# A change to a kernel

A Trainium2 kernel in raw Bass. Each change is traced through the code before it is run; then its result is given, and at the end why.

## The inputs

From the reference program:

~~~python
kernel_name = 'mk_recurrent_d1_jaxref_r8_e8dd9a'
~~~

The reference program's inputs, by name, type and shape:

~~~text
L0_attn_x: float32 [2, 2048, 128]
L0_attn_time_decay: float32 [16, 1]
L0_attn_time_first: float32 [16, 1]
L0_attn_time_mix: float32 [1, 1, 128]
L0_attn_Wk: float32 [128, 128]
L0_attn_Wv: float32 [128, 128]
L0_attn_Wr: float32 [128, 128]
L0_attn_Wo: float32 [128, 128]
L0_ffn_Wg: float32 [128, 8]
L0_ffn_bg: float32 [8]
L0_ffn_W1: float32 [8, 128, 512]
L0_ffn_b1: float32 [8, 512]
L0_ffn_W2: float32 [8, 512, 128]
L0_ffn_b2: float32 [8, 128]
~~~

## The kernel

This version passes the check below. Parts that the changes do not touch are left out, as marked.

~~~python
from contextlib import ExitStack
import concourse.bass as bass
from concourse import mybir
F32 = mybir.dt.float32
BF16 = mybir.dt.bfloat16
F16 = mybir.dt.float16
I32 = mybir.dt.int32
ALU = mybir.AluOpType
ACT = mybir.ActivationFunctionType
AX = mybir.AxisListType
P = 128
BATCH, T = 2, 2048
TOK = BATCH * T
NT = TOK // P
BLK = 512
TPB = BLK // P
NB = TOK // BLK
NBB = NB // BATCH
HEADS = 16
HEAD = P // HEADS
E = 8
HID = 512
HC = HID // P
RING = 8
OUT_RING = 8
HELD = 16
SLOTS = NT + E - 1
TURNS = -(-SLOTS // RING)
NS = TURNS * RING
GROUP = 8
PROJECT_AFTER = 6
PROJECT_EVERY = 4
SPARE = NS * P
XLOADS = 8
STAT = 6
LN_EPS = 1e-5
K_EPS = 1e-16
K_CLAMP = 60.0
INV_AFTER = 2 * NBB
EARLY = 3 * NBB
LATE = BATCH * 3 * NBB - EARLY
EXP_AFTER = 9
WARM_UP = 46
TAYLOR = 9
SMALL_DECAY = 0.5
ROUND = 12582912.0
HALF_STEP = 127.0 / 256.0
BQ = E * HC
BK = 3 * BQ
class Steps:
    def __init__(self, eng, sem):
        self.eng, self.sem, self.n = eng, sem, 0
    def link(self, ins, meanwhile=None):
        ins.then_inc(self.sem, 1)
        self.n = self.n + 1
        if meanwhile:
            meanwhile()
        self.eng.wait_ge(self.sem, self.n)
class Picks:
    def __init__(self, eng, name, table, top):
        self.eng, self.name, self.table, self.top = eng, name, table, top
        self.regs, self.vals = [], []
    def fetch_for(self, n):
        if n % GROUP or n >= NS:
            return
        m = n // GROUP
        if m >= 2:
            for r in self.regs[m - 2]:
                self.eng.free_register(r)
        regs = [self.eng.alloc_register(f"{self.name}_{n + i}") for i in range(GROUP)]
        self.eng.load(regs, self.table[0:1, n:n + GROUP])
        self.regs.append(regs)
        self.vals += [self.eng.snap(r, donate=True, min_val=0, max_val=self.top) for r in regs]
    def of(self, n):
        return self.vals[n]
def mixture_kernel(nc, x, time_decay, time_first, time_mix, Wk, Wv, Wr, Wo, Wg, bg, W1, b1, W2, b2, out):
    ctx = ExitStack()
    with ctx:
        def sb(name, shape, dt=F32):
            return ctx.enter_context(nc.sbuf_tensor(name, shape, dt))
        def bank(name):
            return ctx.enter_context(nc.psum_tensor(name, [P, BLK], F32))
        def sem(name):
            return ctx.enter_context(nc.semaphore(name))
        xn_rows = nc.dram_tensor("xn_rows", [TOK, P], F32).ap()
        g_rows = nc.dram_tensor("g_rows", [TOK + SPARE, P], F32).ap()
# ... lines 87 to 92 left out
        kT = sb("kT", [P, TOK])
        vT = sb("vT", [P, TOK])
        rT = sb("rT", [P, TOK])
# ... lines 96 to 124 left out
        ef = sb("ef", [P, 1])
        ident = sb("ident", [P, P])
# ... lines 127 to 131 left out
        keep = sb("keep", [P, NB])
# ... lines 133 to 141 left out
        first = sb("first", [P, E])
# ... lines 143 to 173 left out
        pad_f = sb("pad_f", [P, NS])
        gidx = sb("gidx", [P, NT], I32)
        sidx = sb("sidx", [P, NS], I32)
        lgT_f = lgT[:, :, :].rearrange("p b t -> p (b t)")
        ecmp, match, rcmp = (lgT_f[:, m * NS * E:m * NS * E + n * E].rearrange("p (n e) -> p n e", e=E)
                             for m, n in enumerate((NS, NS, NT)))
        esum = sb("esum", [P, NS])
        etab = sb("etab", [P, NS], I32)
        xg = [sb(f"xg{j}", [P, P]) for j in range(RING)]
        xgT = sb("xgT", [P, HELD, P])
        w1e = [sb(f"w1e{j}", [P, HID]) for j in range(2)]
        gout = [sb(f"gout{j}", [P, P]) for j in range(OUT_RING)]
        z = sb("z", [P, 2, BLK + 1])
        zk, zkv = z[:, 0, :], z[:, 1, :]
        ohhi_f = ohhi_hidif[:, :, :, :].rearrange("p a n s -> p (a n s)").bitcast(F32)
        hidT = [ohhi_f[:, m * HID:(m + 1) * HID] for m in range(2)]
        xnT_f = xnT[:, :, :].rearrange("p b t -> p (b t)")
        rw = [xnT_f[:, m * BLK:(m + 1) * BLK] for m in range(2)]
        ohlo_f = ohlo[:, :, :].rearrange("p n s -> p (n s)").bitcast(F32)
        den, rden, num, signum = (ohlo_f[:, m * BLK:(m + 1) * BLK] for m in range(4))
        psX, psH0, psH1, psT0, psT1, psY, psS, psG = [bank(f"ps{i}") for i in range(8)]
        psH, psT = [psH0, psH1], [psT0, psT1]
        psXg, psYe = [psX, psT0], [psY, psT1]
        psK = [psY, psH0, psH1]
        psL = [psH0, psH1]
        psB = [psG, psS]
        psR, psW = psX, psY
        ld_x = [sem(f"ld_x{j}") for j in range(XLOADS)]
        ld_proj = sem("ld_proj")
        ld_small = sem("ld_small")
        ld_w1 = sem("ld_w1")
        ld_w2 = sem("ld_w2")
        ld_dec = sem("ld_dec")
        ld_bias = sem("ld_bias")
        bias_clear = sem("bias_clear")
        ones_ready = sem("ones_ready")
        consts = sem("consts")
        pool_step = sem("pool_step")
        dve_step = sem("dve_step")
        act_step = sem("act_step")
        bias_ready = sem("bias_ready")
# ... lines 215 to 242 left out
        idx_ready = sem("idx_ready")
        experts_ready = sem("experts_ready")
        kvr_ps = sem("kvr_ps")
        kvr_out = sem("kvr_out")
        gathered = [sem(f"gathered{j}") for j in range(RING)]
        scattered = [sem(f"scattered{j}") for j in range(OUT_RING)]
        xgT_ps = sem("xgT_ps")
        layer1_in = sem("layer1_in")
        w1e_in = [sem(f"w1e_in{m}") for m in range(2)]
        b1T_ps = sem("b1T_ps")
        b1T_ready = sem("b1T_ready")
        hid_ps = sem("hid_ps")
        hid_ready = sem("hid_ready")
        y_ps = sem("y_ps")
        g_ready = sem("g_ready")
        k_capped = sem("k_capped")
        kef_ready = sem("kef_ready")
        k_ready = sem("k_ready")
        rw_ready = sem("rw_ready")
        s_ps = sem("s_ps")
        s_ready = sem("s_ready")
        g_loaded = [sem(f"g_loaded{c}") for c in range(NB)]
        gated = sem("gated")
        prod_ready = sem("prod_ready")
        out_dve = sem("out_dve")
        stored = sem("stored")
        NCONST = 17
        KVR = [(w, c) for b in range(BATCH) for w in range(3) for c in range(b * NBB, (b + 1) * NBB)]
        AFTER_KVR = {pair: m + 1 for m, pair in enumerate(KVR)}
        bank_of = lambda m: psK[m % 3] if m < EARLY else psG
        x_v = x.rearrange("b (n p) d -> p (b n) d", p=P)
        out_v = out.rearrange("b (n p) d -> p (b n) d", p=P)
        xn_v = xn_rows.rearrange("(n p) d -> p n d", p=P)
        g_v = g_rows[0:TOK, :].rearrange("(n p) d -> p n d", p=P)
        HALF = HN = NT // 2
        block = ctx.enter_context(nc.Block())
        @block.sync
        def _(sp):
            for j in range(XLOADS):
                tiles = slice(j * NT // XLOADS, (j + 1) * NT // XLOADS)
                sp.dma_start(x_sb[:, tiles, :], x_v[:, tiles, :]).then_inc(ld_x[j], 16)
            for t, w in enumerate((Wk, Wv, Wr, Wo)):
                sp.dma_start(wnat[:, t, :], w).then_inc(ld_proj, 16)
            sp.wait_ge(bias_clear, 1)
# ... lines 287 to 311 left out
            for j in range(OUT_RING):
                sp.wait_ge(scattered[j], 16 * len(range(j, SLOTS, OUT_RING)))
            sp.wait_ge(rw_ready, NB)
            for c in range(NB):
                tiles = slice(c * TPB, (c + 1) * TPB)
# ... lines 317 to 323 left out
        def _(pool):
# ... lines 325 to 329 left out
            g.affine_select(out=ident[:, :], in_=ident[:, :], compare_op=ALU.not_equal, fill=1.0, base=0,
                            pattern=[[-1, P]], channel_multiplier=1).then_inc(consts, 1)
            g.memset(bgp[:, :], 0.0)
            g.memset(b2_nat[:, :], 0.0).then_inc(bias_clear, 1)
            step.link(g.memset(wgpad[:, :, :], 0.0))
            step.link(g.memset(before_q[:, :], 0.0))
            g.affine_select(out=before_q[:, :], in_=before_q[:, :], compare_op=ALU.is_gt, fill=-1.0 / P, base=0,
                            pattern=[[1, P]], channel_multiplier=-1).then_inc(consts, 1)
            g.memset(ones_q[:, :], 1.0 / P).then_inc(consts, 1)
            step.link(g.memset(keep[:, :], 1.0))
            g.memset(keep[:, :].rearrange("p (b k) -> p b k", b=BATCH)[:, :, 0], 0.0).then_inc(consts, 1)
            g.memset(all_on[:, :], 1.0).then_inc(consts, 1)
            g.memset(xnT[:, :, 0], 0.0).then_inc(consts, 1)
            for n in range(1, TAYLOR + 1):
                last = g.memset(minus_over_n[:, n - 1:n], -1.0 / n)
            last.then_inc(consts, 1)
            g.iota(first[:, :], pattern=[[-1, E]], base=E, channel_multiplier=0,
                   allow_small_or_imprecise_dtypes=True).then_inc(consts, 1)
            step.link(g.iota(iota_f[:, :], pattern=[[1, P]], base=0, channel_multiplier=0,
                             allow_small_or_imprecise_dtypes=True))
            g.tensor_scalar(iota_q[:, :], iota_f[:, :], -1.0 / P, None, ALU.mult).then_inc(consts, 1)
            step.link(g.iota(iota_s[:, :], pattern=[[1, NS]], base=0, channel_multiplier=0,
                             allow_small_or_imprecise_dtypes=True))
            g.tensor_copy(iota_sh[:, :], iota_s[:, 0:NT]).then_inc(consts, 1)
            g.iota(place_e[:, :], pattern=[[1, E]], base=1, channel_multiplier=0,
                   allow_small_or_imprecise_dtypes=True).then_inc(consts, 1)
            g.iota(ranks_e[:, :], pattern=[[-1, E]], base=E - 1, channel_multiplier=0,
                   allow_small_or_imprecise_dtypes=True).then_inc(consts, 1)
            step.link(g.iota(row_at[:, :], pattern=[[P, NT]], base=0, channel_multiplier=1,
                             allow_small_or_imprecise_dtypes=True))
            g.tensor_scalar(row_at[:, :], row_at[:, :], 1.0 / P, None, ALU.mult).then_inc(consts, 1)
            g.memset(rexp[:, :], -1.0).then_inc(consts, 1)
            g.memset(tok1[:, :], 0.0).then_inc(consts, 1)
            step.link(g.iota(tokc[:, :], pattern=[[P, NT]], base=-TOK // 2, channel_multiplier=1,
                             allow_small_or_imprecise_dtypes=True))
            g.tensor_copy(tokc_h[:, :, :], tokc[:, :].unsqueeze(2).to_broadcast([P, NT, 2])).then_inc(consts, 1)
            g.iota(padrow[:, :], pattern=[[P, NS]], base=TOK + 1, channel_multiplier=1,
                   allow_small_or_imprecise_dtypes=True).then_inc(consts, 1)
            g.memset(z[:, :, :], 0.0).then_inc(consts, 1)
            pool.wait_ge(ld_small, 16 * 2)
            g.tensor_copy(wgpad[:, :, 0:E], wg[:, :].unsqueeze(1).to_broadcast([P, TPB, E])).then_inc(wg_ready, 1)
            pool.wait_ge(dec_ready, 1)
            step.link(g.tensor_scalar(ydec[:, :], dec[:, :], SMALL_DECAY, None, ALU.min))
            g.tensor_scalar(small[:, :], dec[:, :], SMALL_DECAY, None, ALU.is_le)
            step.link(g.tensor_scalar(ytab[:, :], minus_over_n[:, :], ydec[:, 0:1], None, ALU.mult))
            g.tensor_scalar(large[:, :], small[:, :], -1.0, 1.0, ALU.mult, ALU.add)
            step.link(g.tensor_scalar(ser[:, :], ytab[:, TAYLOR - 1:TAYLOR], 1.0, None, ALU.add))
            for n in range(TAYLOR - 1, 0, -1):
                step.link(g.tensor_scalar(ser[:, :], ser[:, :], ytab[:, n - 1:n], 1.0, ALU.mult, ALU.add))
            g.tensor_tensor(ser[:, :], ser[:, :], small[:, :], ALU.mult)
            step.link(g.tensor_tensor(a_exp[:, :], a_exp[:, :], large[:, :], ALU.mult))
            g.tensor_tensor(a[:, :], a_exp[:, :], ser[:, :], ALU.add).then_inc(decay_ready, 1)
            for k in range(NB):
                if k % NBB == 0:
                    pool.wait_ge(ln_ready, k // NBB + 1)
                for j in range(2):
                    n = k * TPB + j
                    last = g.tensor_scalar(xn_sb[:, n, :], x_sb[:, n, :], rstd[:, n:n + 1], nbias[:, n:n + 1],
                                           ALU.mult, ALU.add)
                last.then_inc(xn_pool, 1)
            def gather(s):
                j = s % RING
                if s >= RING:
                    pool.wait_ge(xgT_ps, s - RING + 1)
                g.indirect_dma_start(xg[j][:, :], None, xn_rows,
                                     bass.IndirectOffsetOnAxis(gidx[:, s:s + 1], 0)).then_inc(gathered[j], 16)
            def scatter(s):
                j = s % OUT_RING
                pool.wait_ge(g_ready, s + 1)
                g.indirect_dma_start(g_rows, bass.IndirectOffsetOnAxis(sidx[:, s:s + 1], 0), gout[j][:, :],
                                     None).then_inc(scattered[j], 16)
            pool.wait_ge(gidx_ready, 1)
            pool.wait_ge(xn_stored, 16 * BATCH)
            for s in range(RING):
                gather(s)
            pool.wait_ge(idx_ready, 1)
            for s in range(SLOTS):
                if s + RING < NT:
                    gather(s + RING)
                if s >= 2:
                    scatter(s - 2)
# ... lines 411 to 413 left out
        def _(dve):
# ... lines 415 to 417 left out
            def stats_tile():
                n = with_stats[0]
                with_stats[0] += 1
                if n % (NT // XLOADS) == 0:
                    dve.wait_ge(ld_x[n // (NT // XLOADS)], 16)
                return v.bn_stats(stats[:, n, :], x_sb[:, n, :])
            def finish_stats(h, go_on):
# ... lines 425 to 430 left out
                v.scalar_tensor_tensor(out=var[:, t], in0=var[:, t], scalar=1.0 / P, in1=newt[:, t],
                                       op0=ALU.mult, op1=ALU.add).then_inc(var_ready, 1)
                go_on()
                go_on()
# ... lines 435 to 447 left out
            def normalise_tile():
                n = own_tiles[normalised[0]]
                normalised[0] += 1
                v.tensor_scalar(xn_sb[:, n, :], x_sb[:, n, :], rstd[:, n:n + 1], nbias[:, n:n + 1],
                                ALU.mult, ALU.add).then_inc(xn_dve, 1)
            def normalise_first_half():
                if normalised[0] < len(own_tiles) // 2:
                    normalise_tile()
            def mix_shifted(k):
                dve.wait_ge(mixed_a, k + 1)
                b, c = divmod(k, NBB)
                if c:
                    dve.wait_ge(xnT_ready, k + 1)
                v.scalar_tensor_tensor(out=xmT[:, k * BLK:(k + 1) * BLK], in0=xnT[:, b, c * BLK:(c + 1) * BLK],
                                       scalar=omt[:, 0:1], in1=xmT[:, k * BLK:(k + 1) * BLK],
                                       op0=ALU.mult, op1=ALU.add).then_inc(xm_ready, 1)
            while with_stats[0] < HALF - TPB:
                stats_tile()
            dve.wait_ge(ld_small, 16 * 2)
            v.tensor_scalar(omt[:, :], tmix[:, :], -1.0, 1.0, ALU.mult, ALU.add).then_inc(omt_ready, 1)
            while with_stats[0] < HALF:
                last = stats_tile()
# ... lines 470 to 479 left out
            def pick_experts(h):
# ... lines 481 to 492 left out
                v.tensor_tensor_scan(cum[:, h, :, :].rearrange("p e n -> p (e n)"),
                                     all_on[:, :],
                                     oh[:, h, :, :].rearrange("p e n -> p (e n)"), 0.0,
                                     ALU.mult, ALU.add).then_inc(oh_ready, 1)
            def place_rows():
                dve.wait_ge(rank_ps, 1)
# ... lines 499 to 510 left out
            grid_of = lambda a: a.rearrange("p n (j two) -> p n j two", two=2)
            def rows_onehot(n0, n1):
                shape = [P, n1 - n0, P // 2, 2]
                return v.tensor_tensor(grid_of(ohlo[:, n0:n1, :]), pairs(iota_q[:, :]).to_broadcast(shape),
                                       lo_h[:, n0:n1, :].unsqueeze(2).to_broadcast(shape), ALU.is_equal)
            def split_bias():
                dve.wait_ge(ld_bias, 16 * 4)
                step.link(v.tensor_copy(b2_part[:, 0, :], b2_nat[:, :]))
                step.link(v.tensor_tensor(b2_rest[:, 0, :], b2_nat[:, :], b2_part[:, 0, :], ALU.subtract))
                step.link(v.tensor_copy(b2_part[:, 1, :], b2_rest[:, 0, :]))
                step.link(v.tensor_tensor(b2_rest[:, 1, :], b2_rest[:, 0, :], b2_part[:, 1, :], ALU.subtract))
                step.link(v.tensor_copy(b2_part[:, 2, :], b2_rest[:, 1, :]))
                for j in range(3):
                    rows = slice(j * BQ, (j + 1) * BQ)
                    last = v.tensor_copy(b2_rows[rows, :], b2_part[rows, j, :])
                last.then_inc(bias_ready, 1)
# ... lines 527 to 543 left out
            def diagonal(a):
                return bass.AP(a, 0, [[NS + E - 1, P], [1, NS], [1, E]])
            def cap_keys(b):
                here = slice(b * T, (b + 1) * T)
                dve.wait_ge(kvr_out, AFTER_KVR[0, (b + 1) * NBB - 1])
                v.tensor_scalar(kT[:, here], kT[:, here], K_CLAMP, None, ALU.min).then_inc(k_capped, 1)
            v.tensor_copy(ends[:, :], psR[:, NT * E:NT * E + E])
            step.link(v.tensor_scalar(whole_up[:, :], psR[:, NT * E:NT * E + E], -HALF_STEP, ROUND, ALU.add, ALU.add))
# ... lines 552 to 557 left out
            inv = psG[:, 0:NT]
            v.tensor_scalar(gidx[:, :], inv, float(TOK // 2), None, ALU.add).then_inc(gidx_ready, 1)
            v.tensor_scalar(etab[:, :], esum[:, :], float(E - 1), None, ALU.min)
            step.link(v.tensor_tensor(moved[:, :], iota_s[:, :], esum[:, :], ALU.subtract))
            step.link(v.tensor_scalar(late[:, :], moved[:, :], float(HELD), float(HELD), ALU.is_ge, ALU.mult))
            v.tensor_tensor(ttab[:, :], moved[:, :], late[:, :], ALU.subtract).then_inc(experts_ready, 1)
            v.tensor_scalar(tok1[:, E - 1:E - 1 + NT], inv, float(TOK // 2 + 1), None, ALU.add)
            step.link(v.tensor_tensor(rcmp[:, :, :], row_at[:, :].unsqueeze(2).to_broadcast([P, NT, E]),
                                      ends[:, :].unsqueeze(1).to_broadcast([P, NT, E]), ALU.is_ge))
            step.link(v.tensor_reduce(rexp[:, E - 1:E - 1 + NT], rcmp[:, :, :], AX.X, ALU.add))
            step.link(v.tensor_tensor(match[:, :, :], diagonal(rexp), ranks_e[:, :].unsqueeze(1).to_broadcast([P, NS, E]),
                                      ALU.is_equal))
            step.link(v.tensor_tensor(match[:, :, :], match[:, :, :], diagonal(tok1), ALU.mult))
            step.link(v.tensor_reduce(moved[:, :], match[:, :, :], AX.X, ALU.add))
            step.link(v.scalar_tensor_tensor(out=pad_f[:, :], in0=moved[:, :], scalar=0.0, in1=padrow[:, :],
                                             op0=ALU.is_equal, op1=ALU.mult))
            v.scalar_tensor_tensor(out=sidx[:, :], in0=moved[:, :], scalar=-1.0, in1=pad_f[:, :],
                                   op0=ALU.add, op1=ALU.add).then_inc(idx_ready, 1)
            cap_keys(0)
            mix_shifted(5)
            mix_shifted(6)
            mix_shifted(7)
            def attend(q):
                here = slice(q * BLK, (q + 1) * BLK)
                half_a, half_b = slice(0, BLK // 2), slice(BLK // 2, BLK)
                decay = a[:, 0:1].to_broadcast([P, BLK])
                n0 = step.n
                CARRY, KV, SCAN_K, SCAN_KV, DEN, NUM, RDEN_A, SIGNUM, RDEN_B = range(1, 10)
                v.tensor_scalar(z[:, :, 0:1], z[:, :, BLK:BLK + 1], keep[:, q:q + 1], None,
                                ALU.mult).then_inc(dve_step, 1)
                dve.wait_ge(kvr_out, AFTER_KVR[1, q])
                v.tensor_tensor(vT[:, here], kT[:, here], vT[:, here], ALU.mult).then_inc(dve_step, 1)
                dve.wait_ge(dve_step, n0 + CARRY)
                v.tensor_tensor_scan(zk[:, 1:BLK + 1], decay, kT[:, here], zk[:, 0:1],
                                     ALU.mult, ALU.add).then_inc(dve_step, 1)
                dve.wait_ge(dve_step, n0 + KV)
                v.tensor_tensor_scan(zkv[:, 1:BLK + 1], decay, vT[:, here], zkv[:, 0:1],
                                     ALU.mult, ALU.add).then_inc(dve_step, 1)
                dve.wait_ge(dve_step, n0 + SCAN_K)
                dve.wait_ge(kef_ready, q + 1)
                v.tensor_tensor(den[:, :], kef[:, here], zk[:, 0:BLK], ALU.add).then_inc(dve_step, 1)
                dve.wait_ge(dve_step, n0 + SCAN_KV)
                v.scalar_tensor_tensor(out=num[:, :], in0=vT[:, here], scalar=ef[:, 0:1],
                                       in1=zkv[:, 0:BLK], op0=ALU.mult, op1=ALU.add).then_inc(dve_step, 1)
                dve.wait_ge(dve_step, n0 + DEN)
                v.reciprocal(rden[:, half_a], den[:, half_a]).then_inc(dve_step, 1)
                dve.wait_ge(dve_step, n0 + NUM)
                dve.wait_ge(kvr_out, AFTER_KVR[2, q])
                v.scalar_tensor_tensor(out=signum[:, :], in0=rT[:, here], scalar=1.0, in1=num[:, :],
                                       op0=ALU.add, op1=ALU.mult).then_inc(dve_step, 1)
                v.reciprocal(rden[:, half_b], den[:, half_b]).then_inc(dve_step, 1)
                dve.wait_ge(dve_step, n0 + SIGNUM)
                if q >= 2:
                    dve.wait_ge(s_ps, q - 1)
                v.scalar_tensor_tensor(out=rw[q % 2][:, half_a], in0=signum[:, half_a], scalar=0.5,
                                       in1=rden[:, half_a], op0=ALU.mult, op1=ALU.mult)
                dve.wait_ge(dve_step, n0 + RDEN_B)
                v.scalar_tensor_tensor(out=rw[q % 2][:, half_b], in0=signum[:, half_b], scalar=0.5,
                                       in1=rden[:, half_b], op0=ALU.mult, op1=ALU.mult).then_inc(rw_ready, 1)
                step.n = n0 + RDEN_B
            dve.wait_ge(decay_ready, 1)
            for q in range(NB):
                if q == 2:
                    cap_keys(1)
                dve.wait_ge(k_ready, q + 1)
                attend(q)
            dve.wait_ge(s_ready, NB)
            for c in range(NB + 1):
                if c < NB:
                    cols = slice(c * TPB, (c + 1) * TPB)
                    dve.wait_ge(gated, c + 1)
                    v.tensor_tensor(g_sb[:, cols, :], g_sb[:, cols, :], s_sb[:, cols, :],
                                    ALU.mult).then_inc(prod_ready, 1)
                if c:
                    cols = slice((c - 1) * TPB, c * TPB)
                    dve.wait_ge(prod_ready, c)
                    v.tensor_tensor(g_sb[:, cols, :], g_sb[:, cols, :], x_sb[:, cols, :],
                                    ALU.add).then_inc(out_dve, 1)
        @block.scalar
        def _(act):
            s = nc.scalar
            act.dma_start(tdec[:, :], time_decay.to_broadcast([HEADS, HEAD])).then_inc(ld_dec, 16)
            act.dma_start(tfir[:, :], time_first.to_broadcast([HEADS, HEAD])).then_inc(ld_dec, 16)
            act.dma_start(tmix[:, :], time_mix.rearrange("a b d -> d (a b)")).then_inc(ld_small, 16)
            act.dma_start(wg[:, :], Wg).then_inc(ld_small, 16)
            def deviation(h):
                t = slice(h * HALF, (h + 1) * HALF)
                act.wait_ge(var_ready, h + 1)
                s.activation(std[:, t], var[:, t], ACT.Sqrt, bias=eps[:, 0:1]).then_inc(std_ready, 1)
            act.wait_ge(consts, 1)
            for j in range(3):
                rows = slice(j * BQ, (j + 1) * BQ)
# ... lines 650 to 652 left out
            s.activation(dec[:, :], tdec[:, :], ACT.Exp).then_inc(act_step, 1)
            s.activation(ef[:, :], tfir[:, :], ACT.Exp).then_inc(act_step, 1)
            act.wait_ge(act_step, 1)
            s.activation(a_exp[:, :], dec[:, :], ACT.Exp, scale=-1.0).then_inc(dec_ready, 1)
            def normalise(k):
                n = k * TPB + 2
                act.wait_ge(ln_ready, k // NBB + 1)
                s.activation(xn_sb[:, n, :], x_sb[:, n, :], ACT.Identity, bias=nbias[:, n:n + 1],
                             scale=rstd[:, n:n + 1]).then_inc(xn_act, 1)
            def copy_xnT(k):
                b, c = divmod(k, NBB)
                act.wait_ge(xnT_ps, k + 1)
                s.copy(xnT[:, b, 1 + c * BLK:1 + (c + 1) * BLK], psT[k % 2][:, :]).then_inc(xnT_ready, 1)
            def mix_here(k):
                b, c = divmod(k, NBB)
                act.wait_ge(xnT_ready, k + 1)
                s.mul(xmT[:, k * BLK:(k + 1) * BLK], xnT[:, b, 1 + c * BLK:1 + (c + 1) * BLK],
                      tmix[:, 0:1]).then_inc(mixed_a, 1)
            def copy_logits(h):
                act.wait_ge(logits_ps, h + 1)
                s.activation(lgT[:, h, :], psL[h][:, :], ACT.Identity, bias=bgp[:, 0:1]).then_inc(lg_ready, 1)
# ... lines 674 to 698 left out
            act.wait_ge(wT_ps, 1)
            s.copy(wT[:, :, :].rearrange("p t d -> p (t d)"), psW[:, :]).then_inc(wT_ready, 1)
            act.wait_ge(b1T_ps, 1)
            s.copy(b1T[:, :], psT1[:, 0:BQ]).then_inc(b1T_ready, 1)
            def exp_k(q):
                here = slice(q * BLK, (q + 1) * BLK)
                act.wait_ge(k_capped, q // NBB + 1)
                s.activation(kT[:, here], kT[:, here], ACT.Exp).then_inc(k_ready, 1)
            def scale_k(q):
                here = slice(q * BLK, (q + 1) * BLK)
                act.wait_ge(k_ready, q + 1)
                act.wait_ge(act_step, 2)
                s.activation(kef[:, here], kT[:, here], ACT.Copy, bias=K_EPS, scale=ef[:, 0:1]
                             ).then_inc(kef_ready, 1)
            experts = Picks(act, "act_expert", etab, E - 1)
            def copy_xgT(n):
                act.wait_ge(xgT_ps, n + 1)
                s.copy(xgT[:, n % HELD, :], psXg[n % 2][:, 0:P]).then_inc(layer1_in, 1)
            def relu(n):
                act.wait_ge(hid_ps, n + 1)
                for c in range(HC):
                    cols = slice(c * P, (c + 1) * P)
                    last = s.activation(hidT[n % 2][:, cols], psH[n % 2][:, cols], ACT.Relu,
                                        bias=b1T[:, bass.ds(experts.of(n) * HC + c, 1)])
                last.then_inc(hid_ready, 1)
            def copy_y(n):
                act.wait_ge(y_ps, n + 1)
                if n >= OUT_RING:
                    act.wait_ge(scattered[n % OUT_RING], 16 * (n // OUT_RING))
                s.copy(gout[n % OUT_RING][:, :], psYe[n % 2][:, 0:P]).then_inc(g_ready, 1)
            def copy_s(q):
                act.wait_ge(s_ps, q + 1)
                s.copy(s_sb[:, q * TPB:(q + 1) * TPB, :], psS[:, :].rearrange("p (n d) -> p n d", d=P)
                       ).then_inc(s_ready, 1)
            def copy_kvr(m):
                t, c = KVR[m]
                here = slice(c * BLK, (c + 1) * BLK)
                act.wait_ge(kvr_ps, m + 1)
                ps = bank_of(m)
                if t < 2:
                    s.copy((kT, vT)[t][:, here], ps[:, :]).then_inc(kvr_out, 1)
                else:
                    s.activation(rT[:, here], ps[:, :], ACT.Tanh, scale=0.5).then_inc(kvr_out, 1)
            for m in range(INV_AFTER):
                copy_kvr(m)
                if m < NBB - 1:
                    mix_here(NBB + 1 + m)
            s.activation(sqrt_eps[:, :], eps[:, :], ACT.Exp)
            for m in range(INV_AFTER, EARLY):
                if m == EARLY - 1:
                    copy_xgT(0)
                copy_kvr(m)
            exp_k(0)
            scale_k(0)
            exp_k(1)
            act.wait_ge(experts_ready, 1)
            act.wait_ge(b1T_ready, 1)
            act.wait_ge(inv_ps, 1)
            act.wait_ge(xn_stored, 16 * BATCH)
            experts.fetch_for(0)
            for n in range(SLOTS):
                if n + 1 < NT:
                    copy_xgT(n + 1)
                relu(n)
                if n < LATE:
                    copy_kvr(EARLY + n)
                if n < NBB - 2:
                    exp_k(n + 2)
                if 1 <= n < NBB:
                    scale_k(n)
                if EXP_AFTER <= n < EXP_AFTER + NBB:
                    exp_k(NBB + n - EXP_AFTER)
                if EXP_AFTER < n <= EXP_AFTER + NBB:
                    scale_k(NBB + n - 1 - EXP_AFTER)
                q, r = divmod(n - PROJECT_AFTER, PROJECT_EVERY)
                if n >= PROJECT_AFTER and r == 1 and q < NB:
                    copy_s(q)
                if n:
# ... lines 777 to 785 left out
        def _(pe):
            t = nc.tensor
            pe.wait_ge(ones_ready, 1)
            for m in range(WARM_UP):
                t.matmul(psS[:, :], ones[:, :], ones[:, 0:1].to_broadcast([P, BLK]), start=True, stop=True)
            pe.wait_ge(consts, NCONST)
            def transposes(k):
                pe.wait_ge(xn_pool, k + 1)
                pe.wait_ge(xn_act, k + 1)
                pe.wait_ge(xn_dve, k + 1)
                if k >= 2:
                    pe.wait_ge(xnT_ready, k - 1)
                for j in range(TPB):
                    last = t.transpose(psT[k % 2][:, j * P:(j + 1) * P], xn_sb[:, k * TPB + j, :], ident[:, :])
                last.then_inc(xnT_ps, 1)
            def logits(k):
                h, j = divmod(k, NBB)
                if k == 0:
                    pe.wait_ge(wg_ready, 1)
                pe.wait_ge(xnT_ready, k + 1)
                last = t.matmul(psL[h][:, :], wgpad[:, :, :].rearrange("p j c -> p (j c)")[:, j * P:(j + 1) * P],
                                xnT[:, h, 1 + j * BLK:1 + (j + 1) * BLK], start=j == 0, stop=j == NBB - 1)
                if j == NBB - 1:
                    last.then_inc(logits_ps, 1)
            def logits_by_token(h):
                pe.wait_ge(lg_ready, h + 1)
                for i in range(TPB):
                    last = t.transpose(psB[h][:, i * P:(i + 1) * P], lgT[:, h, i * P:(i + 1) * P], ident[:, :])
                last.then_inc(gates, 1)
            def ranks():
                EN = E * NT // 2
                flat = lambda a: a[:, h, :, :].rearrange("p e n -> p (e n)")
                upto = lambda b, e0, e1: cum[:, b, e0:e1, NT // 2 - 1]
                pe.wait_ge(oh_ready, 2)
                for h in range(BATCH):
                    here = psR[:, h * EN:(h + 1) * EN]
                    t.matmul(here, ones_q[:, :], flat(cum), start=True, stop=False)
                    t.matmul(here, before_q[:, :], flat(oh), start=False, stop=False)
                    if h:
                        t.matmul(here, ones_q[:, :], upto(0, 0, E).unsqueeze(2).to_broadcast([P, E, NT // 2]),
                                 start=False, stop=True)
                    else:
                        t.matmul(psR[:, NT // 2:EN], ones_q[:, :],
                                 upto(1, 0, E - 1).unsqueeze(2).to_broadcast([P, E - 1, NT // 2]),
                                 start=False, stop=True)
                t.matmul(psR[:, 2 * EN:2 * EN + E], ones_q[:, :], upto(0, 0, E), start=True, stop=False)
                last = t.matmul(psR[:, 2 * EN:2 * EN + E], ones_q[:, :], upto(1, 0, E), start=False, stop=True)
                last.then_inc(rank_ps, 1)
            def kvr(m):
                w, c = KVR[m]
                if m > EARLY:
                    pe.wait_ge(kvr_out, m)
                elif m == EARLY:
                    pe.wait_ge(idx_ready, 1)
                elif m >= 3:
                    pe.wait_ge(kvr_out, m - 2)
                pe.wait_ge(xm_ready, c + 1)
                last = t.matmul(bank_of(m)[:, :], wT[:, w, :], xmT[:, c * BLK:(c + 1) * BLK], start=True, stop=True)
                last.then_inc(kvr_ps, 1)
            transposes(0)
            transposes(1)
            logits(0)
            transposes(2)
            logits(1)
            transposes(3)
            logits(2)
            logits(3)
# ... lines 853 to 862 left out
            for m in range(4):
                last = t.transpose(psW[:, m * P:(m + 1) * P], wnat[:, m, :], ident[:, :])
            last.then_inc(wT_ps, 1)
            logits_by_token(1)
            pe.wait_ge(xnT_ready, NB)
            pe.wait_ge(ld_bias, 16 * 4)
            t.transpose(psT1[:, 0:BQ], b1_nat[:, :], ident[0:BQ, 0:BQ]).then_inc(b1T_ps, 1)
            pe.wait_ge(wT_ready, 1)
            for m in range(3):
                kvr(m)
            ranks()
            for m in range(3, INV_AFTER):
                kvr(m)
            for upto, tiles in enumerate((range(HN), range(HN, HN + HN // 2), range(HN + HN // 2, NT)), 1):
                pe.wait_ge(onehots, upto)
                for n in tiles:
                    last = t.matmul(psG[:, 0:NT], ohlo[:, n, :], ohhi[:, n, :], start=(n == 0), stop=(n == NT - 1))
            last.then_inc(inv_ps, 1)
            def transpose_rows(n):
                pe.wait_ge(gathered[n % RING], 16 * (n // RING + 1))
                t.transpose(psXg[n % 2][:, 0:P], xg[n % RING][:, :], ident[:, :]).then_inc(xgT_ps, 1)
            def layer1(n):
                pe.wait_ge(layer1_in, min(n, NT - 1) + 1)
                pe.wait_ge(w1e_in[n % 2], 16 * (n // 2 + 1))
                for c in range(HC):
                    cols = slice(c * P, (c + 1) * P)
                    last = t.matmul(psH[n % 2][:, cols], w1e[n % 2][:, cols],
                                    xgT[:, bass.ds(held.of(n), 1), :].rearrange("p o t -> p (o t)"),
                                    start=True, stop=True)
                last.then_inc(hid_ps, 1)
            def layer2(n):
                e = experts.of(n)
                if n >= 2:
                    pe.wait_ge(g_ready, n - 1)
                t.matmul(psYe[n % 2][:, 0:P], sel[:, bass.ds(e, 1), :].rearrange("p o t -> p (o t)"), b2_rows[:, :],
                         start=True, stop=False)
                pe.wait_ge(hid_ready, n + 1)
                for c in range(HC):
                    cols = slice(c * P, (c + 1) * P)
                    last = t.matmul(psYe[n % 2][:, 0:P], hidT[n % 2][:, cols],
                                    w2[:, bass.ds(e * HC + c, 1), :].rearrange("p o d -> p (o d)"),
                                    start=False, stop=c == HC - 1)
                last.then_inc(y_ps, 1)
            def project(q):
                pe.wait_ge(rw_ready, q + 1)
                if q:
                    pe.wait_ge(s_ready, q)
                for j in range(TPB):
                    last = t.matmul(psS[:, j * P:(j + 1) * P], rw[q % 2][:, j * P:(j + 1) * P], wT[:, 3, :],
                                    start=True, stop=True)
                last.then_inc(s_ps, 1)
            experts = Picks(pe, "pe_expert", etab, E - 1)
            held = Picks(pe, "pe_held", ttab, HELD - 1)
            for m in range(INV_AFTER, EARLY):
                kvr(m)
            transpose_rows(0)
            pe.wait_ge(experts_ready, 1)
            pe.wait_ge(bias_ready, 1)
            pe.wait_ge(sel_ready, 3)
            pe.wait_ge(ld_w2, 16)
            experts.fetch_for(0)
            held.fetch_for(0)
            for n in range(SLOTS):
                if n + 1 < NT:
                    transpose_rows(n + 1)
                if n < 2:
                    pe.wait_ge(kvr_out, EARLY - 1 + n)
                layer1(n)
                if n < LATE:
                    kvr(EARLY + n)
                if n:
                    layer2(n - 1)
                experts.fetch_for(n + GROUP // 2)
                held.fetch_for(n + GROUP // 2)
                q, r = divmod(n - PROJECT_AFTER, PROJECT_EVERY)
                if n >= PROJECT_AFTER and r == 0 and q < NB:
                    project(q)
            layer2(SLOTS - 1)
_INS = ['L0_attn_x', 'L0_attn_time_decay', 'L0_attn_time_first', 'L0_attn_time_mix', 'L0_attn_Wk', 'L0_attn_Wv',
        'L0_attn_Wr', 'L0_attn_Wo', 'L0_ffn_Wg', 'L0_ffn_bg', 'L0_ffn_W1', 'L0_ffn_b1', 'L0_ffn_W2', 'L0_ffn_b2']
def kernel(**inputs):
# ... lines 944 to 949 left out
    for name in _INS:
        arr = _np.ascontiguousarray(inputs[name])
        arrays[f"in_{name}"] = arr
        args.append(nc.dram_tensor(f"in_{name}", arr.shape, _mybir.dt.from_np(arr.dtype), kind="ExternalInput").ap())
    args.append(nc.dram_tensor("out_x", (BATCH, T, P), F32, kind="ExternalOutput").ap())
# ... lines 955 to 958 left out
~~~

## The check

Each version is built for the chip and then run in the instruction-level simulator with its race detector on. The run must end, and the outputs must be finite and agree with the reference within bounds. A version can fail by a data race, a semaphore race, a deadlock, NaN or inf, wrong values, a read of memory that it has not written, or a refusal by the build. The simulator fills memory that was never written with NaN and refuses most reads of bytes that still belong to an earlier tile.

## Change 1, to the kernel above

~~~diff
--- before.py
+++ after.py
@@ -24,12 +24,15 @@
 RING = 8
 OUT_RING = 8
 HELD = 16
+BATCHES = [(0, 1), (1, 2)] + [(n, n + 2) for n in range(2, NT, 2)]
+BATCH_AT = {first: m for m, (first, end) in enumerate(BATCHES)}
+BATCH_OF = [m for m, (first, end) in enumerate(BATCHES) for _ in range(first, end)]
 SLOTS = NT + E - 1
 TURNS = -(-SLOTS // RING)
 NS = TURNS * RING
 GROUP = 8
-PROJECT_AFTER = 6
-PROJECT_EVERY = 4
+PROJECT_AFTER = 14
+PROJECT_EVERY = 3
 SPARE = NS * P
 XLOADS = 8
 STAT = 6
@@ -183,17 +186,18 @@
         xgT = sb("xgT", [P, HELD, P])
         w1e = [sb(f"w1e{j}", [P, HID]) for j in range(2)]
         gout = [sb(f"gout{j}", [P, P]) for j in range(OUT_RING)]
-        z = sb("z", [P, 2, BLK + 1])
-        zk, zkv = z[:, 0, :], z[:, 1, :]
+        zk = sb("zk", [P, BLK + 1])
+        kv_carry = sb("kv_carry", [P, 1])
         ohhi_f = ohhi_hidif[:, :, :, :].rearrange("p a n s -> p (a n s)").bitcast(F32)
         hidT = [ohhi_f[:, m * HID:(m + 1) * HID] for m in range(2)]
         xnT_f = xnT[:, :, :].rearrange("p b t -> p (b t)")
         rw = [xnT_f[:, m * BLK:(m + 1) * BLK] for m in range(2)]
         ohlo_f = ohlo[:, :, :].rearrange("p n s -> p (n s)").bitcast(F32)
-        den, rden, num, signum = (ohlo_f[:, m * BLK:(m + 1) * BLK] for m in range(4))
+        den, rden = (ohlo_f[:, m * BLK:(m + 1) * BLK] for m in range(2))
         psX, psH0, psH1, psT0, psT1, psY, psS, psG = [bank(f"ps{i}") for i in range(8)]
         psH, psT = [psH0, psH1], [psT0, psT1]
-        psXg, psYe = [psX, psT0], [psY, psT1]
+        num, decay_ps = psG, psT0
+        psYe = [psY, psT1]
         psK = [psY, psH0, psH1]
         psL = [psH0, psH1]
         psB = [psG, psS]
@@ -269,7 +273,7 @@
         NCONST = 17
         KVR = [(w, c) for b in range(BATCH) for w in range(3) for c in range(b * NBB, (b + 1) * NBB)]
         AFTER_KVR = {pair: m + 1 for m, pair in enumerate(KVR)}
-        bank_of = lambda m: psK[m % 3] if m < EARLY else psG
+        bank_of = lambda m: psK[m % 3] if m < EARLY else psS
         x_v = x.rearrange("b (n p) d -> p (b n) d", p=P)
         out_v = out.rearrange("b (n p) d -> p (b n) d", p=P)
         xn_v = xn_rows.rearrange("(n p) d -> p n d", p=P)
@@ -365,7 +369,7 @@
             g.tensor_copy(tokc_h[:, :, :], tokc[:, :].unsqueeze(2).to_broadcast([P, NT, 2])).then_inc(consts, 1)
             g.iota(padrow[:, :], pattern=[[P, NS]], base=TOK + 1, channel_multiplier=1,
                    allow_small_or_imprecise_dtypes=True).then_inc(consts, 1)
-            g.memset(z[:, :, :], 0.0).then_inc(consts, 1)
+            g.memset(zk[:, :], 0.0).then_inc(consts, 1)
             pool.wait_ge(ld_small, 16 * 2)
             g.tensor_copy(wgpad[:, :, 0:E], wg[:, :].unsqueeze(1).to_broadcast([P, TPB, E])).then_inc(wg_ready, 1)
             pool.wait_ge(dec_ready, 1)
@@ -390,7 +394,7 @@
             def gather(s):
                 j = s % RING
                 if s >= RING:
-                    pool.wait_ge(xgT_ps, s - RING + 1)
+                    pool.wait_ge(xgT_ps, BATCH_OF[s - RING] + 1)
                 g.indirect_dma_start(xg[j][:, :], None, xn_rows,
                                      bass.IndirectOffsetOnAxis(gidx[:, s:s + 1], 0)).then_inc(gathered[j], 16)
             def scatter(s):
@@ -580,42 +584,51 @@
             def attend(q):
                 here = slice(q * BLK, (q + 1) * BLK)
                 half_a, half_b = slice(0, BLK // 2), slice(BLK // 2, BLK)
-                decay = a[:, 0:1].to_broadcast([P, BLK])
                 n0 = step.n
-                CARRY, KV, SCAN_K, SCAN_KV, DEN, NUM, RDEN_A, SIGNUM, RDEN_B = range(1, 10)
-                v.tensor_scalar(z[:, :, 0:1], z[:, :, BLK:BLK + 1], keep[:, q:q + 1], None,
+                opens = q % NBB == 0
+                decay = lambda n: decay_ps[:, 0:1].to_broadcast([P, n])
+                CARRY, KV, SCAN_K, SCAN_KV, KV_CARRY, DEN, NUM, RDEN_A, SIGNUM, RDEN_B = range(1, 11)
+                v.tensor_scalar(zk[:, 0:1], zk[:, BLK:BLK + 1], keep[:, q:q + 1], None,
                                 ALU.mult).then_inc(dve_step, 1)
                 dve.wait_ge(kvr_out, AFTER_KVR[1, q])
                 v.tensor_tensor(vT[:, here], kT[:, here], vT[:, here], ALU.mult).then_inc(dve_step, 1)
                 dve.wait_ge(dve_step, n0 + CARRY)
-                v.tensor_tensor_scan(zk[:, 1:BLK + 1], decay, kT[:, here], zk[:, 0:1],
+                v.tensor_tensor_scan(zk[:, 1:BLK + 1], decay(BLK), kT[:, here], zk[:, 0:1],
                                      ALU.mult, ALU.add).then_inc(dve_step, 1)
                 dve.wait_ge(dve_step, n0 + KV)
-                v.tensor_tensor_scan(zkv[:, 1:BLK + 1], decay, vT[:, here], zkv[:, 0:1],
-                                     ALU.mult, ALU.add).then_inc(dve_step, 1)
-                dve.wait_ge(dve_step, n0 + SCAN_K)
+                if opens:
+                    v.memset(num[:, 0:1], 0.0)
+                    v.tensor_tensor_scan(num[:, 1:BLK], decay(BLK - 1), vT[:, q * BLK:(q + 1) * BLK - 1], 0.0,
+                                         ALU.mult, ALU.add).then_inc(dve_step, 1)
+                else:
+                    v.tensor_tensor_scan(num[:, :], decay(BLK), vT[:, q * BLK - 1:(q + 1) * BLK - 1], kv_carry[:, 0:1],
+                                         ALU.mult, ALU.add).then_inc(dve_step, 1)
+                dve.wait_ge(dve_step, n0 + SCAN_KV)
+                v.tensor_copy(kv_carry[:, :], num[:, BLK - 1:BLK]).then_inc(dve_step, 1)
                 dve.wait_ge(kef_ready, q + 1)
                 v.tensor_tensor(den[:, :], kef[:, here], zk[:, 0:BLK], ALU.add).then_inc(dve_step, 1)
-                dve.wait_ge(dve_step, n0 + SCAN_KV)
+                dve.wait_ge(dve_step, n0 + KV_CARRY)
                 v.scalar_tensor_tensor(out=num[:, :], in0=vT[:, here], scalar=ef[:, 0:1],
-                                       in1=zkv[:, 0:BLK], op0=ALU.mult, op1=ALU.add).then_inc(dve_step, 1)
+                                       in1=num[:, :], op0=ALU.mult, op1=ALU.add).then_inc(dve_step, 1)
                 dve.wait_ge(dve_step, n0 + DEN)
                 v.reciprocal(rden[:, half_a], den[:, half_a]).then_inc(dve_step, 1)
                 dve.wait_ge(dve_step, n0 + NUM)
                 dve.wait_ge(kvr_out, AFTER_KVR[2, q])
-                v.scalar_tensor_tensor(out=signum[:, :], in0=rT[:, here], scalar=1.0, in1=num[:, :],
+                v.scalar_tensor_tensor(out=num[:, :], in0=rT[:, here], scalar=1.0, in1=num[:, :],
                                        op0=ALU.add, op1=ALU.mult).then_inc(dve_step, 1)
                 v.reciprocal(rden[:, half_b], den[:, half_b]).then_inc(dve_step, 1)
                 dve.wait_ge(dve_step, n0 + SIGNUM)
                 if q >= 2:
                     dve.wait_ge(s_ps, q - 1)
-                v.scalar_tensor_tensor(out=rw[q % 2][:, half_a], in0=signum[:, half_a], scalar=0.5,
+                v.scalar_tensor_tensor(out=rw[q % 2][:, half_a], in0=num[:, half_a], scalar=0.5,
                                        in1=rden[:, half_a], op0=ALU.mult, op1=ALU.mult)
                 dve.wait_ge(dve_step, n0 + RDEN_B)
-                v.scalar_tensor_tensor(out=rw[q % 2][:, half_b], in0=signum[:, half_b], scalar=0.5,
+                v.scalar_tensor_tensor(out=rw[q % 2][:, half_b], in0=num[:, half_b], scalar=0.5,
                                        in1=rden[:, half_b], op0=ALU.mult, op1=ALU.mult).then_inc(rw_ready, 1)
                 step.n = n0 + RDEN_B
             dve.wait_ge(decay_ready, 1)
+            dve.wait_ge(b1T_ready, 1)
+            step.link(v.tensor_copy(decay_ps[:, 0:1], a[:, :]))
             for q in range(NB):
                 if q == 2:
                     cap_keys(1)
@@ -711,9 +724,11 @@
                 s.activation(kef[:, here], kT[:, here], ACT.Copy, bias=K_EPS, scale=ef[:, 0:1]
                              ).then_inc(kef_ready, 1)
             experts = Picks(act, "act_expert", etab, E - 1)
-            def copy_xgT(n):
-                act.wait_ge(xgT_ps, n + 1)
-                s.copy(xgT[:, n % HELD, :], psXg[n % 2][:, 0:P]).then_inc(layer1_in, 1)
+            def copy_xgT(m):
+                first, end = BATCHES[m]
+                act.wait_ge(xgT_ps, m + 1)
+                s.copy(xgT[:, first % HELD:first % HELD + end - first, :].rearrange("p n t -> p (n t)"),
+                       psX[:, 0:(end - first) * P]).then_inc(layer1_in, 1)
             def relu(n):
                 act.wait_ge(hid_ps, n + 1)
                 for c in range(HC):
@@ -757,8 +772,8 @@
             act.wait_ge(xn_stored, 16 * BATCH)
             experts.fetch_for(0)
             for n in range(SLOTS):
-                if n + 1 < NT:
-                    copy_xgT(n + 1)
+                if n + 1 in BATCH_AT:
+                    copy_xgT(BATCH_AT[n + 1])
                 relu(n)
                 if n < LATE:
                     copy_kvr(EARLY + n)
@@ -835,9 +850,7 @@
                 w, c = KVR[m]
                 if m > EARLY:
                     pe.wait_ge(kvr_out, m)
-                elif m == EARLY:
-                    pe.wait_ge(idx_ready, 1)
-                elif m >= 3:
+                elif 3 <= m < EARLY:
                     pe.wait_ge(kvr_out, m - 2)
                 pe.wait_ge(xm_ready, c + 1)
                 last = t.matmul(bank_of(m)[:, :], wT[:, w, :], xmT[:, c * BLK:(c + 1) * BLK], start=True, stop=True)
@@ -878,11 +891,16 @@
                 for n in tiles:
                     last = t.matmul(psG[:, 0:NT], ohlo[:, n, :], ohhi[:, n, :], start=(n == 0), stop=(n == NT - 1))
             last.then_inc(inv_ps, 1)
-            def transpose_rows(n):
-                pe.wait_ge(gathered[n % RING], 16 * (n // RING + 1))
-                t.transpose(psXg[n % 2][:, 0:P], xg[n % RING][:, :], ident[:, :]).then_inc(xgT_ps, 1)
+            def transpose_rows(m):
+                first, end = BATCHES[m]
+                if m:
+                    pe.wait_ge(layer1_in, m)
+                for n in range(first, end):
+                    pe.wait_ge(gathered[n % RING], 16 * (n // RING + 1))
+                    last = t.transpose(psX[:, (n - first) * P:(n - first + 1) * P], xg[n % RING][:, :], ident[:, :])
+                last.then_inc(xgT_ps, 1)
             def layer1(n):
-                pe.wait_ge(layer1_in, min(n, NT - 1) + 1)
+                pe.wait_ge(layer1_in, BATCH_OF[min(n, NT - 1)] + 1)
                 pe.wait_ge(w1e_in[n % 2], 16 * (n // 2 + 1))
                 for c in range(HC):
                     cols = slice(c * P, (c + 1) * P)
@@ -907,6 +925,8 @@
                 pe.wait_ge(rw_ready, q + 1)
                 if q:
                     pe.wait_ge(s_ready, q)
+                else:
+                    pe.wait_ge(kvr_out, EARLY + LATE)
                 for j in range(TPB):
                     last = t.matmul(psS[:, j * P:(j + 1) * P], rw[q % 2][:, j * P:(j + 1) * P], wT[:, 3, :],
                                     start=True, stop=True)
@@ -923,8 +943,8 @@
             experts.fetch_for(0)
             held.fetch_for(0)
             for n in range(SLOTS):
-                if n + 1 < NT:
-                    transpose_rows(n + 1)
+                if n + 1 in BATCH_AT:
+                    transpose_rows(BATCH_AT[n + 1])
                 if n < 2:
                     pe.wait_ge(kvr_out, EARLY - 1 + n)
                 layer1(n)
~~~

### Trace

**Step 1. The hunks in order.**
- Constants: adds `BATCHES`, `BATCH_AT`, `BATCH_OF`; `PROJECT_AFTER` 6→14, `PROJECT_EVERY` 4→3.
- Buffers: `z` becomes `zk` and `kv_carry`. `num` moves to psG, `decay_ps` is psT0, `signum` and `psXg` go.
- `bank_of`: late kvr moves from psG to psS.
- Pool: memset of `zk`; `gather` waits on `xgT_ps` per batch.
- DVE `attend`: exclusive kv scan into `num`, ten steps on `dve_step`; a `b1T_ready` wait and a copy into `decay_ps`.
- ACT: `copy_xgT` per batch from psX. Its loop tests `BATCH_AT`.
- PE: `kvr` loses the `idx_ready` wait; `transpose_rows`, `layer1` and the loop use batches; `project(0)` waits `kvr_out` ≥ EARLY+LATE.

**Step 2. Batch tables.** NT=32 gives (0,1),(1,2),(2,4),…,(30,32), which is 17 batches. `BATCH_OF[2]=BATCH_OF[3]=2`, `BATCH_OF[8]=5`, `BATCH_OF[31]=16`. Keys of `BATCH_AT` are 0, 1, 2, 4, …, 30. In xgT, (14,16) takes slots 14:16 and (16,18) takes 0:2, so no slice passes HELD=16. psX takes at most 256 fp32 columns, inside one bank.

**Step 3. psX handover.** Does a transpose overwrite rows that ACT still reads? `transpose_rows(m)` waits `layer1_in` ≥ m, which means batch m-1 has been copied; `copy_xgT(m)` waits `xgT_ps` ≥ m+1. Batch 0 has no such wait, and psX was psR before. `gathered[0]` comes from a gather behind `gidx_ready`, and the DVE reads of psR (`ends`, `whole_up`, the latter linked) come before that increment. Ordered.

**Step 4. Is xgT overwritten too early?** ACT at slot n (odd) writes tiles n+1 and n+2, over tiles n-15 and n-14. `ttab` makes slot n' read tile n' minus its expert count (at most 8). ACT has passed `relu(n-1)`, so hid_ps ≥ n and layer1 through n-1 is done; layer1(n) reads tile n-8 or later. Disjoint. In the other direction, layer1(3) waits `BATCH_OF[3]+1`=3, the batch holding tiles 2 and 3; layer1(38) waits 17, the total.

**Step 5. Gather recycling and a possible cycle.** gather(8) waits xgT_ps ≥ 1, gather(10) and gather(11) wait ≥ 3, gather(31) waits `BATCH_OF[23]+1`=13, where batch 12 is (22,24). Each count covers the transpose of the old occupant. Can PE starve? The batch (16,18) is transposed at PE slot 15 and needs gather(17), which Pool issues at s=9 after scatter(6), so it needs g_ready 7. ACT produces that well before slot 15. The last batch at PE slot 29 needs gather(31) at s=23, after scatter(20). No cycle.

**Step 6. Start-up.** PE runs transpose_rows(0), then at slot 0 transpose_rows(1) waits layer1_in 1. ACT gives it at m=11, before copy_kvr(11), needing only kvr_out 11 from copies already done. ACT slot 0 copies batch 1 before relu(0); PE slot 1 waits layer1_in 2. Closed.

**Step 7. psS.** Its earlier user is `logits_by_token(1)` through psB[1]. kvr(12) now writes psS with no wait of its own. PE has passed `oh_ready` ≥ 2 in `ranks()` and `experts_ready`, both from DVE after pick_experts(1). pick_experts is partly left out, so its psS reads are not visible; the printed scan that increments `oh_ready` ends it. kvr(13..23) each wait kvr_out ≥ m. project(0) waits 24; the 24th comes from copy_kvr(23) at ACT slot 11. Each later project waits `s_ready` ≥ q.
Was the removed `idx_ready` wait guarding anything else? It kept psG while DVE read `inv` for `tok1`; psG now receives no PE write after the inverse. kvr(12) still waits xm_ready 5, and Pool still waits `idx_ready` before it scatters.

**Step 8. The new project schedule.** project(q) falls at n=14+3q, last 35; copy_s(q) at 15+3q, last 36; SLOTS is 39. project(1) at slot 17 needs copy_s(0) at ACT slot 15. attend(2) waits s_ps ≥ 1, from PE slot 14. Does ACT block before that? exp_k(4) at ACT slot 9 waits k_capped 2, issued before attend(2), and needs attend(1) plus kvr_out 16 (slot 3). attend(1) needs no s_ps. project(0)'s wait for 24 rests on ACT slots through 11, which need nothing from a project. No cycle.

**Step 9. psG as `num`.** Last psG reads are `gidx` and `tok1` on DVE, followed by linked DVE steps. PE wrote psG up to inv_ps. After that only DVE touches it, so no bank collision.

**Step 10. psT0 as `decay_ps`.** Last writer transposes(6), last reader copy_xnT(6). PE waits xnT_ready NB before the b1 transpose, ACT waits b1T_ps, and DVE waits b1T_ready. psYe uses psY and psT1, transposes use psX. No printed later use of psT0. Column 0 is written and linked before the first scan reads it.

**Step 11. Counting in `attend`.** Issue order is CARRY 1, KV 2, SCAN_K 3, SCAN_KV 4, KV_CARRY 5, DEN 6, NUM 7, RDEN_A 8, SIGNUM 9, RDEN_B 10, matching `range(1, 11)`. The bare memset has no increment, and the scan beside it writes columns 1:512 only. Could the memset be unfinished when NUM reads column 0? The Trainium skill (PSUM page) calls the VectorE queue strict FIFO, and its Vector page warns that a same-engine read after write needs a semaphore or an intervening op. Here the scan, its wait, the carry copy and its wait lie between. Den needs SCAN_K=3 and waits 4. NUM overwrites `num` in place after waiting 5, so the carry has been read. SIGNUM waits 7, rw half_a waits 9, half_b waits 10. The next block's write of `num` waits its own KV, issued behind the rw reads.

**Step 12. Values.** Old zkv[t] is the state before token t. At q=0 and q=4, num[0]=0 and 511 elements of vT feed columns 1..511. Otherwise num[0]=a·carry+vT[q·512-1], where carry is the previous state at column 511, saved before NUM overwrites it. vT[q·512-1] already holds k·v from the previous attend, and ACT writes each vT block once. kv_carry is first read at q=1, after q=0 wrote it. `zk` keeps its inclusive form, with keep=0 at q=0 and q=4.

**Step 13. Operand rules.** The Trainium skill (PSUM page) allows a VectorE instruction one tensor input from PSUM. The scans take decay from PSUM and kT or vT from SBUF; NUM takes vT and `num`; SIGNUM rT and `num`; rw `num` and rden. All PSUM writes are fp32. SBUF use shrinks.

**Step 14. Weighing.** No fault follows from the printed lines. The riskiest access is kvr(12) into psS without its old wait; `pe.wait_ge(oh_ready, 2)` in `ranks()` closes it. Next is in-place `num`, closed by the KV_CARRY wait. Left-out lines leave a small doubt. The forecast is a pass.

Verdict before the run: it passes the check (chance of passing: 90 in 100).

### Result

The version passed the check. It also gave the right result on a Trainium2 chip.

## Why change 1 passed

A near version failed with a data race:

~~~text
RaceCondition: Single-core race (core 0)
WRITE(ps3) without proper synchronization with prior op READ(ps3) which is DVE instruction #133, but this WRITE is only synchronized with DVE instructions through #132.
Prior Instruction I-1048 : DVE TensorScalarPtr wait:S[dve_step]>=59 out=[dt.float32@xnT_set:[[4098, 128], [1, 256]]] in=[dt.float32@ps3_set:[[512, 128], [1, 256]], 0.5, dt.float32@ohlo_set+512:[[2048, 128], [1, 256]]] op0=AluOpType.mult reverse0=False op1=AluOpType.mult reverse1=False apply_transpose=False is_tensor_scalar_addr=False is_scalar_tensor_tensor=True is_tensor_tensor_scan=False negate_second_output=False 
[cut]
~~~

From that version to this one (the hunks that bear on the fault; 4 others are left out):

~~~diff
--- before.py
+++ after.py
@@ -197,5 +197,5 @@
         psX, psH0, psH1, psT0, psT1, psY, psS, psG = [bank(f"ps{i}") for i in range(8)]
         psH, psT = [psH0, psH1], [psT0, psT1]
-        num, decay_ps = psT0[:, 0:BLK // 2], psT0[:, BLK // 2:BLK // 2 + 1]
+        num, decay_ps = psG, psT0
         psYe = [psY, psT1]
         psK = [psY, psH0, psH1]
@@ -584,9 +584,9 @@
             def attend(q):
                 here = slice(q * BLK, (q + 1) * BLK)
+                half_a, half_b = slice(0, BLK // 2), slice(BLK // 2, BLK)
                 n0 = step.n
-                decay = lambda n: decay_ps.to_broadcast([P, n])
-                CARRY, KV, SCAN_K, DEN = range(1, 5)
-                SCAN_KV, KV_CARRY, NUM, RDEN, SIGNUM = range(1, 6)
-                ONE_HALF = 5
+                opens = q % NBB == 0
+                decay = lambda n: decay_ps[:, 0:1].to_broadcast([P, n])
+                CARRY, KV, SCAN_K, SCAN_KV, KV_CARRY, DEN, NUM, RDEN_A, SIGNUM, RDEN_B = range(1, 11)
                 v.tensor_scalar(zk[:, 0:1], zk[:, BLK:BLK + 1], keep[:, q:q + 1], None,
                                 ALU.mult).then_inc(dve_step, 1)
@@ -596,38 +596,38 @@
                 v.tensor_tensor_scan(zk[:, 1:BLK + 1], decay(BLK), kT[:, here], zk[:, 0:1],
                                      ALU.mult, ALU.add).then_inc(dve_step, 1)
+                dve.wait_ge(dve_step, n0 + KV)
+                if opens:
+                    v.memset(num[:, 0:1], 0.0)
+                    v.tensor_tensor_scan(num[:, 1:BLK], decay(BLK - 1), vT[:, q * BLK:(q + 1) * BLK - 1], 0.0,
+                                         ALU.mult, ALU.add).then_inc(dve_step, 1)
+                else:
+                    v.tensor_tensor_scan(num[:, :], decay(BLK), vT[:, q * BLK - 1:(q + 1) * BLK - 1], kv_carry[:, 0:1],
+                                         ALU.mult, ALU.add).then_inc(dve_step, 1)
+                dve.wait_ge(dve_step, n0 + SCAN_KV)
+                v.tensor_copy(kv_carry[:, :], num[:, BLK - 1:BLK]).then_inc(dve_step, 1)
                 dve.wait_ge(kef_ready, q + 1)
-                dve.wait_ge(dve_step, n0 + SCAN_K)
                 v.tensor_tensor(den[:, :], kef[:, here], zk[:, 0:BLK], ALU.add).then_inc(dve_step, 1)
-                for h in range(2):
-                    half = slice(h * BLK // 2, (h + 1) * BLK // 2)
-                    c0 = q * BLK + h * BLK // 2
-                    c1 = c0 + BLK // 2
-                    m0 = n0 + DEN + h * ONE_HALF
-                    if q % NBB == 0 and h == 0:
-                        v.memset(num[:, 0:1], 0.0)
-                        v.tensor_tensor_scan(num[:, 1:BLK // 2], decay(BLK // 2 - 1), vT[:, c0:c1 - 1], 0.0,
-                                             ALU.mult, ALU.add).then_inc(dve_step, 1)
-                    else:
-                        v.tensor_tensor_scan(num[:, :], decay(BLK // 2), vT[:, c0 - 1:c1 - 1], kv_carry[:, 0:1],
-                                             ALU.mult, ALU.add).then_inc(dve_step, 1)
-                    dve.wait_ge(dve_step, m0 + SCAN_KV)
-                    v.tensor_copy(kv_carry[:, :], num[:, BLK // 2 - 1:BLK // 2]).then_inc(dve_step, 1)
-                    dve.wait_ge(dve_step, m0 + KV_CARRY)
-                    v.scalar_tensor_tensor(out=num[:, :], in0=vT[:, c0:c1], scalar=ef[:, 0:1], in1=num[:, :],
-                                           op0=ALU.mult, op1=ALU.add).then_inc(dve_step, 1)
-                    v.reciprocal(rden[:, half], den[:, half]).then_inc(dve_step, 1)
-                    dve.wait_ge(dve_step, m0 + NUM)
-                    dve.wait_ge(kvr_out, AFTER_KVR[2, q])
-                    v.scalar_tensor_tensor(out=num[:, :], in0=rT[:, c0:c1], scalar=1.0, in1=num[:, :],
-                                           op0=ALU.add, op1=ALU.mult).then_inc(dve_step, 1)
-                    dve.wait_ge(dve_step, m0 + SIGNUM)
-                    if q >= 2 and h == 0:
-                        dve.wait_ge(s_ps, q - 1)
-                    last = v.scalar_tensor_tensor(out=rw[q % 2][:, half], in0=num[:, :], scalar=0.5,
-                                                  in1=rden[:, half], op0=ALU.mult, op1=ALU.mult)
-                last.then_inc(rw_ready, 1)
-                step.n = n0 + DEN + 2 * ONE_HALF
+                dve.wait_ge(dve_step, n0 + KV_CARRY)
+                v.scalar_tensor_tensor(out=num[:, :], in0=vT[:, here], scalar=ef[:, 0:1],
+                                       in1=num[:, :], op0=ALU.mult, op1=ALU.add).then_inc(dve_step, 1)
+                dve.wait_ge(dve_step, n0 + DEN)
+                v.reciprocal(rden[:, half_a], den[:, half_a]).then_inc(dve_step, 1)
+                dve.wait_ge(dve_step, n0 + NUM)
+                dve.wait_ge(kvr_out, AFTER_KVR[2, q])
+                v.scalar_tensor_tensor(out=num[:, :], in0=rT[:, here], scalar=1.0, in1=num[:, :],
+                                       op0=ALU.add, op1=ALU.mult).then_inc(dve_step, 1)
+                v.reciprocal(rden[:, half_b], den[:, half_b]).then_inc(dve_step, 1)
+                dve.wait_ge(dve_step, n0 + SIGNUM)
+                if q >= 2:
+                    dve.wait_ge(s_ps, q - 1)
+                v.scalar_tensor_tensor(out=rw[q % 2][:, half_a], in0=num[:, half_a], scalar=0.5,
+                                       in1=rden[:, half_a], op0=ALU.mult, op1=ALU.mult)
+                dve.wait_ge(dve_step, n0 + RDEN_B)
+                v.scalar_tensor_tensor(out=rw[q % 2][:, half_b], in0=num[:, half_b], scalar=0.5,
+                                       in1=rden[:, half_b], op0=ALU.mult, op1=ALU.mult).then_inc(rw_ready, 1)
+                step.n = n0 + RDEN_B
             dve.wait_ge(decay_ready, 1)
-            step.link(v.tensor_copy(decay_ps, a[:, :]))
+            dve.wait_ge(b1T_ready, 1)
+            step.link(v.tensor_copy(decay_ps[:, 0:1], a[:, :]))
             for q in range(NB):
                 if q == 2:
~~~

The easiest break is reuse of the single `num` buffer. The next block's scan, or the `memset` of column 0 at q=4, overwrites bytes that the two rw instructions still read. `dve.wait_ge(dve_step, n0 + KV)` stands before both writes. KV is issued behind those reads, and the skill calls the VectorE queue strict FIFO.

The near version lacked such a wait between halves. It held one half-width `num` in psT0, which is ps3. The h=0 rw instruction carried no increment; only `last.then_inc(rw_ready, 1)` after the loop did. The h=1 scan into `num[:, :]` then had no wait after that read. The printed reader, I-1048, writes 256 columns at offset 0 and reads ps3 and rden's first half, so it is the h=0 rw instruction. The message names no writer; likely it is the h=1 scan, covered only "through #132". The rule comes from the message: for these VectorE instructions, a write must be synchronized with the prior read even on the same engine.

This version makes `num` a full bank in psG and scans once per block, so both rw halves read one finished buffer. Inside a block, the in-place writes wait KV_CARRY and NUM. Late kvr moved to psS, leaving psG to DVE.

The trace in hindsight. The forecast was right. Step 11 decided it: "The next block's write of `num` waits its own KV, issued behind the rw reads." Step 14 ranked kvr(12) into psS above this reuse, though the near run broke on the reuse of `num`.

Step 6 is false in "needing only kvr_out 11": `copy_xgT(0)` waits `xgT_ps` ≥ 1, so it also needs `gathered[0]` at 16, and kvr(11) before that transpose waits kvr_out 9. No cycle follows.

Step 7 rested partly on the left-out part of `pick_experts`. The pass settles that doubt for the simulator; the separate chip run gave the right result. The near version on a chip: not run.

To carry over. When a Vector engine scratch buffer is shrunk or reused across sub-blocks, check that each rewrite follows a wait covering the last read of the earlier contents, even when both are on that one engine and the last reader carries no increment.
